# Rebasing the attention progress semaphore on the accumulator zeroing, and restating the FFN activation-buffer reuse wait

A Trainium2 kernel in raw Bass, reviewed for correctness before it was run.

## The reference

~~~python
import numpy as np
import jax
import jax.numpy as jnp
def _softmax(x, axis=-1):
    return jax.nn.softmax(x, axis=axis)
def _gelu(x):
    return jax.nn.gelu(x, approximate=True)
def _silu(x):
    return jax.nn.silu(x)
def _sigmoid(x):
    return jax.nn.sigmoid(x)
def _layernorm(x, axis=-1, eps=1e-05):
    m = jnp.mean(x, axis=axis, keepdims=True)
    v = jnp.var(x, axis=axis, keepdims=True)
    return (x - m) / jnp.sqrt(v + eps)
def _scatter_add(tgt, idx, src, axis=0):
    return tgt.at[idx].add(src)
def _segment_sum(src, seg, n):
    return jax.ops.segment_sum(src, seg, n)
kernel_name = 'mk_perceiver_d1_seqx_r2_522e7c'
def setup_inputs(seed: int=0):
    np.random.seed(seed)
    _w = jnp.asarray
    def _rec_inputs():
        import jax
        import jax.numpy as jnp
        _rk = jax.random.key(seed)
        x = -0.0002928 + 1 * jax.random.normal(jax.random.fold_in(_rk, 1), (1, 256, 512), jnp.float32)
        _lenS = 256 - jax.random.randint(jax.random.fold_in(_rk, 7), (1,), 0, max(1, 256 // 4) + 1, jnp.int32)
        _lenS2 = 25088 - jax.random.randint(jax.random.fold_in(_rk, 8), (1,), 0, max(1, 25088 // 4) + 1, jnp.int32)
        _ctx_1024P = jax.random.normal(jax.random.fold_in(_rk, 11), (1, 16, 512), jnp.float32)
        _ctx_1024c = jax.random.dirichlet(jax.random.fold_in(_rk, 511), 0.3 * jnp.ones((16,), jnp.float32), (1, 25088))
        _ctx_1024t = jnp.einsum('bsk,bkd->bsd', _ctx_1024c, _ctx_1024P)
        _ctx_1024t = _ctx_1024t * jax.lax.rsqrt(jnp.mean(jnp.square(_ctx_1024t)) + 1e-12) * 0.953939
        ctx_1024 = -1.39393e-06 + 0.999914 * (_ctx_1024t + 0.3 * jax.random.normal(jax.random.fold_in(_rk, 611), (1, 25088, 512), jnp.float32))
        return (x, ctx_1024)
    x, ctx_1024 = _rec_inputs()
    def _L0_xattn_setup():
        import jax, jax.numpy as jnp
        import numpy as np
        NUM_HEADS = 16
        EPS = 1e-05
        def _layernorm(x, gamma, beta):
            mu = jnp.mean(x, axis=-1, keepdims=True)
            var = jnp.var(x, axis=-1, keepdims=True)
            return (x - mu) * jax.lax.rsqrt(var + EPS) * gamma + beta
        key = jax.random.key(seed)
        ks = jax.random.split(key, 10)
        B, L, C = (1, 2048, 512)
        D = C // NUM_HEADS
        s = 0.02
        return {'q': jax.random.normal(ks[0], (B, L, C), dtype=jnp.float32), 'k': jax.random.normal(ks[1], (B, L, C), dtype=jnp.float32), 'v': jax.random.normal(ks[2], (B, L, C), dtype=jnp.float32), 'Wq': jax.random.normal(ks[3], (C, C), dtype=jnp.float32) * s, 'Wk': jax.random.normal(ks[4], (C, C), dtype=jnp.float32) * s, 'Wv': jax.random.normal(ks[5], (C, C), dtype=jnp.float32) * s, 'gq': jnp.ones((D,), jnp.float32), 'bq': jnp.zeros((D,), jnp.float32), 'gk': jnp.ones((D,), jnp.float32), 'bk': jnp.zeros((D,), jnp.float32), 'Wp': jax.random.normal(ks[6], (C, C), dtype=jnp.float32) * s, 'bp': jnp.zeros((C,), jnp.float32)}
    _L0_xattn_all = _L0_xattn_setup()
    _L0_xattn_in = {k: v for k, v in _L0_xattn_all.items() if k in ('Wq', 'Wk', 'Wv', 'gq', 'bq', 'gk', 'bk', 'Wp', 'bp')}
    del _L0_xattn_all
    def _L0_attn_setup():
        import jax, jax.numpy as jnp
        import numpy as np
        B, L, E, H = (1, 2048, 512, 16)
        D = E // H
        EPS = 1e-06
        key = jax.random.key(seed)
        k1, k2, k3 = jax.random.split(key, 3)
        x = jax.random.normal(k1, (B, L, E), dtype=jnp.float32)
        qkv_w = jax.random.normal(k2, (E, 3 * E), dtype=jnp.float32) / np.sqrt(E)
        qkv_b = jnp.zeros((3 * E,), dtype=jnp.float32)
        out_w = jax.random.normal(k3, (E, E), dtype=jnp.float32) / np.sqrt(E)
        out_b = jnp.zeros((E,), dtype=jnp.float32)
        return {'x': x, 'qkv_w': qkv_w, 'qkv_b': qkv_b, 'out_w': out_w, 'out_b': out_b}
    _L0_attn_all = _L0_attn_setup()
    _L0_attn_in = {k: v for k, v in _L0_attn_all.items() if k in ('qkv_w', 'qkv_b', 'out_w', 'out_b')}
    del _L0_attn_all
    def _L0_ffn_setup():
        import jax, jax.numpy as jnp
        import numpy as np
        B, S, H, F, E, K = (2, 1024, 512, 2048, 8, 2)
        def _ln(x, g, b, eps=1e-05):
            m = jnp.mean(x, axis=-1, keepdims=True)
            v = jnp.var(x, axis=-1, keepdims=True)
            return (x - m) / jnp.sqrt(v + eps) * g + b
        def _gelu(x):
            return jax.nn.gelu(x, approximate=False)
        key = jax.random.key(seed)
        ks = jax.random.split(key, 12)
        F2 = F // 2
        return {'hidden_states': jax.random.normal(ks[0], (B, S, H), jnp.float32), 'ln_g': jnp.ones((H,), jnp.float32), 'ln_b': jnp.zeros((H,), jnp.float32), 'router_w': jax.random.normal(ks[1], (H, E), jnp.float32) * 0.01, 'up_W': jax.random.normal(ks[2], (E, H, F), jnp.float32) * 0.02, 'up_b': jnp.zeros((E, F), jnp.float32), 'down_W': jax.random.normal(ks[3], (E, F, H), jnp.float32) * 0.02, 'down_b': jnp.zeros((E, H), jnp.float32), 'spec0_W': jax.random.normal(ks[4], (2, F, F), jnp.float32) * 0.02, 'spec0_b': jnp.zeros((2, F), jnp.float32), 'ln0_g': jnp.ones((2, F), jnp.float32), 'ln0_b': jnp.zeros((2, F), jnp.float32), 'spec1a_W': jax.random.normal(ks[5], (2, F, F2), jnp.float32) * 0.02, 'spec1a_b': jnp.zeros((2, F2), jnp.float32), 'spec1b_W': jax.random.normal(ks[6], (2, F2, F), jnp.float32) * 0.02, 'spec1b_b': jnp.zeros((2, F), jnp.float32), 'ln1_g': jnp.ones((2, F), jnp.float32), 'ln1_b': jnp.zeros((2, F), jnp.float32), 'spec2_W': jax.random.normal(ks[7], (2, F, F), jnp.float32) * 0.02, 'spec2_b': jnp.zeros((2, F), jnp.float32)}
    _L0_ffn_all = _L0_ffn_setup()
    _L0_ffn_in = {k: v for k, v in _L0_ffn_all.items() if k in ('ln_g', 'ln_b', 'router_w', 'up_W', 'up_b', 'down_W', 'down_b', 'spec0_W', 'spec0_b', 'ln0_g', 'ln0_b', 'spec1a_W', 'spec1a_b', 'spec1b_W', 'spec1b_b', 'ln1_g', 'ln1_b', 'spec2_W', 'spec2_b')}
    del _L0_ffn_all
    return {'x': x, 'ctx_1024': ctx_1024, 'L0_xattn_Wq': _L0_xattn_in['Wq'], 'L0_xattn_Wk': _L0_xattn_in['Wk'], 'L0_xattn_Wv': _L0_xattn_in['Wv'], 'L0_xattn_gq': _L0_xattn_in['gq'], 'L0_xattn_bq': _L0_xattn_in['bq'], 'L0_xattn_gk': _L0_xattn_in['gk'], 'L0_xattn_bk': _L0_xattn_in['bk'], 'L0_xattn_Wp': _L0_xattn_in['Wp'], 'L0_xattn_bp': _L0_xattn_in['bp'], 'L0_attn_qkv_w': _L0_attn_in['qkv_w'], 'L0_attn_qkv_b': _L0_attn_in['qkv_b'], 'L0_attn_out_w': _L0_attn_in['out_w'], 'L0_attn_out_b': _L0_attn_in['out_b'], 'L0_ffn_ln_g': _L0_ffn_in['ln_g'], 'L0_ffn_ln_b': _L0_ffn_in['ln_b'], 'L0_ffn_router_w': _L0_ffn_in['router_w'], 'L0_ffn_up_W': _L0_ffn_in['up_W'], 'L0_ffn_up_b': _L0_ffn_in['up_b'], 'L0_ffn_down_W': _L0_ffn_in['down_W'], 'L0_ffn_down_b': _L0_ffn_in['down_b'], 'L0_ffn_spec0_W': _L0_ffn_in['spec0_W'], 'L0_ffn_spec0_b': _L0_ffn_in['spec0_b'], 'L0_ffn_ln0_g': _L0_ffn_in['ln0_g'], 'L0_ffn_ln0_b': _L0_ffn_in['ln0_b'], 'L0_ffn_spec1a_W': _L0_ffn_in['spec1a_W'], 'L0_ffn_spec1a_b': _L0_ffn_in['spec1a_b'], 'L0_ffn_spec1b_W': _L0_ffn_in['spec1b_W'], 'L0_ffn_spec1b_b': _L0_ffn_in['spec1b_b'], 'L0_ffn_ln1_g': _L0_ffn_in['ln1_g'], 'L0_ffn_ln1_b': _L0_ffn_in['ln1_b'], 'L0_ffn_spec2_W': _L0_ffn_in['spec2_W'], 'L0_ffn_spec2_b': _L0_ffn_in['spec2_b']}
def reference(x, ctx_1024, L0_xattn_Wq, L0_xattn_Wk, L0_xattn_Wv, L0_xattn_gq, L0_xattn_bq, L0_xattn_gk, L0_xattn_bk, L0_xattn_Wp, L0_xattn_bp, L0_attn_qkv_w, L0_attn_qkv_b, L0_attn_out_w, L0_attn_out_b, L0_ffn_ln_g, L0_ffn_ln_b, L0_ffn_router_w, L0_ffn_up_W, L0_ffn_up_b, L0_ffn_down_W, L0_ffn_down_b, L0_ffn_spec0_W, L0_ffn_spec0_b, L0_ffn_ln0_g, L0_ffn_ln0_b, L0_ffn_spec1a_W, L0_ffn_spec1a_b, L0_ffn_spec1b_W, L0_ffn_spec1b_b, L0_ffn_ln1_g, L0_ffn_ln1_b, L0_ffn_spec2_W, L0_ffn_spec2_b):
    import jax
    import jax.numpy as jnp
    def _L0_xattn_ref(q, k, v, Wq, Wk, Wv, gq, bq, gk, bk, Wp, bp):
        import jax, jax.numpy as jnp
        import numpy as np
        NUM_HEADS = 16
        EPS = 1e-05
        def _layernorm(x, gamma, beta):
            mu = jnp.mean(x, axis=-1, keepdims=True)
            var = jnp.var(x, axis=-1, keepdims=True)
            return (x - mu) * jax.lax.rsqrt(var + EPS) * gamma + beta
        B, Lq, C = q.shape
        Lk = k.shape[1]
        H = NUM_HEADS
        D = C // H
        scale = D ** (-0.5)
        qh = (q @ Wq.T).reshape(B, Lq, H, D).transpose(0, 2, 1, 3)
        kh = (k @ Wk.T).reshape(B, Lk, H, D).transpose(0, 2, 1, 3)
        vh = (v @ Wv.T).reshape(B, Lk, H, D).transpose(0, 2, 1, 3)
        qh = _layernorm(qh, gq, bq) * scale
        kh = _layernorm(kh, gk, bk)
        attn = jax.nn.sigmoid(jnp.einsum('bhqd,bhkd->bhqk', qh, kh))
        x = jnp.einsum('bhqk,bhkd->bhqd', attn, vh)
        x = x.transpose(0, 2, 1, 3).reshape(B, Lq, C)
        return x @ Wp.T + bp
    def _L0_attn_ref(x, qkv_w, qkv_b, out_w, out_b):
        import jax, jax.numpy as jnp
        import numpy as np
        B, L, E, H = (1, 2048, 512, 16)
        D = E // H
        EPS = 1e-06
        b, l, e = x.shape
        qkv = x @ qkv_w + qkv_b
        q, k, v = jnp.split(qkv, 3, axis=-1)
        q = q.reshape(b, l, H, D).transpose(0, 2, 1, 3)
        k = k.reshape(b, l, H, D).transpose(0, 2, 1, 3)
        v = v.reshape(b, l, H, D).transpose(0, 2, 1, 3)
        q_prime = jax.nn.elu(q) + 1.0
        k_prime = jax.nn.elu(k) + 1.0
        kv_prod = jnp.einsum('bhld,bhle->bhlde', k_prime, v)
        kv_cumsum = jnp.cumsum(kv_prod, axis=2)
        context = jnp.einsum('bhld,bhlde->bhle', q_prime, kv_cumsum)
        k_cumsum = jnp.cumsum(k_prime, axis=2)
        norm = jnp.einsum('bhld,bhld->bhl', q_prime, k_cumsum)
        output = context / (norm[..., None] + EPS)
        output = output.transpose(0, 2, 1, 3).reshape(b, l, e)
        return output @ out_w + out_b
    def _L0_ffn_ref(hidden_states, ln_g, ln_b, router_w, up_W, up_b, down_W, down_b, spec0_W, spec0_b, ln0_g, ln0_b, spec1a_W, spec1a_b, spec1b_W, spec1b_b, ln1_g, ln1_b, spec2_W, spec2_b):
        import jax, jax.numpy as jnp
        import numpy as np
        B, S, H, F, E, K = (2, 1024, 512, 2048, 8, 2)
        def _ln(x, g, b, eps=1e-05):
            m = jnp.mean(x, axis=-1, keepdims=True)
            v = jnp.var(x, axis=-1, keepdims=True)
            return (x - m) / jnp.sqrt(v + eps) * g + b
        def _gelu(x):
            return jax.nn.gelu(x, approximate=False)
        b, s, h = hidden_states.shape
        x = hidden_states.reshape(-1, h)
        nx = _ln(x, ln_g, ln_b)
        logits = nx @ router_w
        probs = jax.nn.softmax(logits, axis=-1)
        _, idx = jax.lax.top_k(probs, K)
        mask = jnp.sum(jax.nn.one_hot(idx, probs.shape[-1], dtype=probs.dtype), axis=1)
        w = probs * mask
        w = w / jnp.sum(w, axis=-1, keepdims=True)
        h1 = _gelu(jnp.einsum('th,ehf->etf', nx, up_W) + up_b[:, None, :])
        i0 = jnp.array([0, 4])
        i1 = jnp.array([1, 5])
        i2 = jnp.array([2, 6])
        s0 = _gelu(_ln(jnp.einsum('etf,efg->etg', h1[i0], spec0_W) + spec0_b[:, None, :], ln0_g[:, None, :], ln0_b[:, None, :]))
        t1 = _gelu(jnp.einsum('etf,efg->etg', h1[i1], spec1a_W) + spec1a_b[:, None, :])
        s1 = _ln(jnp.einsum('etg,egf->etf', t1, spec1b_W) + spec1b_b[:, None, :], ln1_g[:, None, :], ln1_b[:, None, :])
        s2 = _gelu(jnp.einsum('etf,efg->etg', h1[i2], spec2_W) + spec2_b[:, None, :])
        h2 = h1.at[i0].set(s0).at[i1].set(s1).at[i2].set(s2)
        out_e = jnp.einsum('etf,efh->eth', h2, down_W) + down_b[:, None, :]
        y = jnp.einsum('eth,te->th', out_e, w) + x
        return y.reshape(hidden_states.shape)
    x = x + _L0_xattn_ref(_layernorm(x, axis=-1), ctx_1024, ctx_1024, L0_xattn_Wq, L0_xattn_Wk, L0_xattn_Wv, L0_xattn_gq, L0_xattn_bq, L0_xattn_gk, L0_xattn_bk, L0_xattn_Wp, L0_xattn_bp)
    x = x + _L0_attn_ref(_layernorm(x, axis=-1), L0_attn_qkv_w, L0_attn_qkv_b, L0_attn_out_w, L0_attn_out_b)
    x = x + _L0_ffn_ref(_layernorm(x, axis=-1), L0_ffn_ln_g, L0_ffn_ln_b, L0_ffn_router_w, L0_ffn_up_W, L0_ffn_up_b, L0_ffn_down_W, L0_ffn_down_b, L0_ffn_spec0_W, L0_ffn_spec0_b, L0_ffn_ln0_g, L0_ffn_ln0_b, L0_ffn_spec1a_W, L0_ffn_spec1a_b, L0_ffn_spec1b_W, L0_ffn_spec1b_b, L0_ffn_ln1_g, L0_ffn_ln1_b, L0_ffn_spec2_W, L0_ffn_spec2_b)
    return x
_drawn_inputs = setup_inputs
def setup_inputs(seed=0):
    import zlib
    import numpy as np
    out = dict(_drawn_inputs(seed))
    spreads = {'L0_xattn_gq': (1.0, 0.2),
     'L0_xattn_bq': (0.0, 0.39),
     'L0_xattn_gk': (1.0, 0.2),
     'L0_xattn_bk': (0.0, 0.1),
     'L0_xattn_bp': (0.0, 0.8),
     'L0_attn_qkv_b': (0.0, 0.8),
     'L0_attn_out_b': (0.0, 0.8),
     'L0_ffn_ln_g': (1.0, 0.6),
     'L0_ffn_ln_b': (0.0, 0.8),
     'L0_ffn_up_b': (0.0, 0.8),
     'L0_ffn_down_b': (0.0, 0.8),
     'L0_ffn_spec0_b': (0.0, 0.1),
     'L0_ffn_ln0_g': (1.0, 0.2),
     'L0_ffn_ln0_b': (0.0, 0.1),
     'L0_ffn_spec1a_b': (0.0, 0.8),
     'L0_ffn_spec1b_b': (0.0, 0.8),
     'L0_ffn_ln1_g': (1.0, 0.6),
     'L0_ffn_ln1_b': (0.0, 0.8),
     'L0_ffn_spec2_b': (0.0, 0.8)}
    factors = {'L0_attn_qkv_w': 8.0,
     'L0_attn_out_w': 8.0,
     'L0_ffn_router_w': 8.0,
     'L0_ffn_up_W': 8.0,
     'L0_ffn_down_W': 8.0,
     'L0_ffn_spec1a_W': 8.0,
     'L0_ffn_spec1b_W': 8.0,
     'L0_ffn_spec2_W': 8.0}
    for name, (base, spread) in spreads.items():
        noise = np.random.default_rng([zlib.crc32(name.encode()), seed]).standard_normal(out[name].shape)
        drawn = base * np.exp(spread * noise) if base else spread * noise
        out[name] = jnp.asarray(drawn.astype(out[name].dtype))
    for name, factor in factors.items():
        out[name] = (out[name] * factor).astype(out[name].dtype)
    return out
~~~

## The kernel before

This version passed the check below.

Parts that the change does not touch are left out, as marked.

~~~python
from contextlib import ExitStack
import concourse.bass as bass
from concourse import mybir
TOK, C, H, D = 256, 512, 16, 32
NK = 25088
P = 128
TT, CT = TOK // P, C // P
KT = NK // P
HG = P // D
NG = H // HG
F, E, HALVES = 2048, 8, 2
FT = F // P
UNROLL = 4
CHUNK = 2048
WR = 4
RAW = 2
LAYERS = [
    ("up0", "gelu", 4, "xn", "h1", 0, False),
    ("spec0", "norm", 16, "h1", "pre", 0, True),
    ("up1", "gelu", 4, "xn", "h1", 1, False),
    ("down0", "down", 16, "h2", "y", 0, False),
    ("spec1a", "gelu", 16, "h1", "h2", 1, False),
# ... lines 23 to 30 left out
OUT_TILES = {"up0": 16, "up1": 16, "up2": 16, "up3": 16, "spec0": 16, "spec1a": 8, "spec1b": 16,
             "spec2": 16, "down0": 0, "down1": 0, "down2": 0, "down3": 0}
NORM_OUT = {"spec0": "h2", "spec1b": "h1"}
NORM_AFTER = {"up1": "spec0", "up2": "spec1b"}
def layer_chunks(name, kt):
    return (E // HALVES) if name.startswith("down") else OUT_TILES[name] * kt * P // CHUNK
NORMS = ["spec0", "spec1b"]
CHUNKS = {n: layer_chunks(n, kt) for n, _, kt, *_ in LAYERS}
CHUNKS_HALF = sum(CHUNKS.values())
TILES_HALF = sum(OUT_TILES.values())
EARLY = {n: max(0, OUT_TILES[n] - CHUNKS[n]) for n in CHUNKS}
EARLY_HALF = sum(EARLY.values())
CHUNK_BASE, FILL_BASE, EARLY_BASE, STAGE_BASE, GATED_BASE = {}, {}, {}, {}, {}
# ... lines 44 to 54 left out
GATED_HALF = _gated
SOURCE = {"spec0": "up0", "spec1a": "up1", "spec1b": "spec1a", "spec2": "up2",
          "down0": "spec0", "down1": "spec1b", "down2": "spec2", "down3": "up3"}
COLS, BIAS_COLS = {}, 0
# ... lines 59 to 62 left out
BIAS = {"up0": ("up_b", 0), "up1": ("up_b", 1), "up2": ("up_b", 2), "up3": ("up_b", 3),
        "spec0": ("spec0_b", 0), "spec1a": ("spec1a_b", 0), "spec1b": ("spec1b_b", 0),
        "spec2": ("spec2_b", 0)}
def perceiver_block(nc, a, out, NKT=KT):
    f32, f32r = mybir.dt.float32, mybir.dt.float32r
    ALU, ACT, AX = mybir.AluOpType, mybir.ActivationFunctionType, mybir.AxisListType.X
    nq = (NKT - 4) // UNROLL
    life = ExitStack()
    with life:
        def sb(name, shape, dt=f32, scope=life):
            return scope.enter_context(nc.sbuf_tensor(name, shape, dt))
        def ps(name, shape, scope):
            return scope.enter_context(nc.psum_tensor(name, shape, f32))
        def sem(name):
            return life.enter_context(nc.semaphore(name))
# ... lines 78 to 125 left out
        mid = ExitStack()
        o_t = sb("o_t", [P, NG, TOK], f32, mid)
        wp = sb("wp", [P, CT, C], f32, mid)
        qkv_w = sb("qkv_w", [P, CT, 3 * C], f32, mid)
# ... lines 130 to 134 left out
        v_one = sb("v_one", [P, TT, H, D + 1], f32, mid)
        qk_t = sb("qk_t", [P, 2, NG, TOK], f32, mid)
        mid_t = sb("mid_t", [P, CT, TOK], f32, mid)
        causal = sb("causal", [P, TOK + P], f32, mid)
# ... lines 139 to 169 left out
        def as_rows(t):
            return t.rearrange("p a b -> p (a b)").rearrange("p (t c) -> p t c", t=TT)
        nx_t, nx, r_b = pre[:, 0:CT], as_rows(pre[:, 8:12]), as_rows(pre[:, 12:16])
        lnv, r_a = as_rows(sq[0][:]), as_rows(sq[1][:])
# ... lines 174 to 179 left out
        t_made, kt_made = sem("t_made"), sem("kt_made")
        s_made, probs_made, av_made = sem("s_made"), sem("probs_made"), sem("av_made")
        v_copied = sem("v_copied")
        w_in = [sem(f"w_in{i}") for i in range(RAW)]
        w_hi_made, w_lo_made, w_used = sem("w_hi_made"), sem("w_lo_made"), sem("w_used")
        f_made = sem("f_made")
        f_read = sem("f_read")
# ... lines 187 to 192 left out
        done = sem("done")
        def wait(eng, s, v):
            if not isinstance(v, int) or v > 0:
                eng.wait_ge(s, v)
        def n_of(it, r, per=1, more=0):
            if isinstance(it, int):
                return per * (4 * it + r) + more
            return it * (4 * per) + (per * r + more)
        def at(half, per_half, q, per_q, more):
            v = half * per_half + more
            return v if isinstance(q, int) and q == 0 else v + q * per_q
        def one(t, i):
            return t[:, i] if isinstance(i, int) else t[:, bass.ds(i, 1)].rearrange("p o t -> p (o t)")
        def per_row(ap2, n):
            return ap2.unsqueeze(2).to_broadcast([ap2.shape[0], ap2.shape[1], n])
        def repeat(ap2, n):
            return ap2.unsqueeze(1).to_broadcast([ap2.shape[0], n, ap2.shape[1]])
        def quads(eng, name, kt):
            n = layer_chunks(name, kt) // 4
            if n == 1:
                yield 0
            else:
                with eng.Fori(0, n) as q:
                    yield q
        block = life.enter_context(nc.Block())
        @block.sync
        def _(sp):
            for name, dst in (("x", x), ("wq", wq), ("wk", wk), ("wv", wv), ("head_vecs", head_vecs)):
                sp.dma_start(dst[:], a[name]).then_inc(once(name + "_in"), 16)
            def load_ctx(it, r):
                wait(sp, ctx_lo_made, n_of(it, r, 1, -3))
                t = n_of(it, r)
                tile = a["ctx"][t] if isinstance(t, int) else \
                    a["ctx"][bass.ds(t, 1)].rearrange("o p n -> (o p) n")
                sp.dma_start(raw[r][:].rearrange("p a b -> p (a b)"), tile).then_inc(raw_in[r], 16)
            for r in range(4):
                load_ctx(0, r)
            for i in range(RAW):
                sp.dma_start(w_raw[i][:], a["w"][i]).then_inc(w_in[i], 16)
            with sp.Fori(1, NKT // 4) as it:
                for r in range(4):
                    load_ctx(it, r)
            sp.wait_ge(av_made, NG * NKT)
            for name, dst in (("wp", wp), ("bias_rows", rows), ("qkv_w", qkv_w), ("out_w", out_w)):
                sp.dma_start(dst[:], a[name]).then_inc(once(name + "_in"), 16)
            sp.wait_ge(once("x2_made"), 1)
            for name, dst in (("ln_rows", lnv), ("router_w", router_w), ("down_b", down_b),
                              ("bias_cols", vec)):
                sp.dma_start(dst[:], a[name]).then_inc(once(name + "_in"), 16)
            with sp.Fori(1, HALVES * CHUNKS_HALF // RAW) as it:
                for i in range(RAW):
                    sp.wait_ge(w_lo_made, it * RAW + (i - RAW + 1))
                    sp.dma_start(w_raw[i][:], a["w"][bass.ds(it * RAW + i, 1)]
                                 .rearrange("o p n -> (o p) n")).then_inc(w_in[i], 16)
            sp.wait_ge(once("result"), 1)
            sp.dma_start(out, x[:]).then_inc(done, 16)
            sp.wait_ge(done, 16)
        @block.gpsimd
        def _(pool):
            g = nc.gpsimd
            own, count = sem("pool_own"), [0]
            def link(ins):
                count[0] += 1
                ins.then_inc(own, 1)
                pool.wait_ge(own, count[0])
            def deviations(n, tag):
                pool.wait_ge(once(tag + "_var"), 1)
# ... lines 260 to 273 left out
            for i in range(2):
                link(g.memset(k_hl[i][:], 0.0))
                link(g.memset(k_hl[i][:, :, 0:3:2, D - 1:D], 1.0))
            g.memset(zeros[:], 0.0).then_inc(once("zeros_made"), 1)
            deviations(TT, "x")
            deviations(TT * H, "q")
            def low_part(it, r):
                pool.wait_ge(ctx_hi_made, n_of(it, r, 1, 1))
                wait(pool, v_made, n_of(it, r, 1, -1))
                g.tensor_tensor(ctx_lo[r % 2][:], raw[r % 4][:], ctx_hi[r % 2][:].bitcast(f32),
                                ALU.subtract).then_inc(ctx_lo_made, 1)
            def deviation(it, r):
# ... lines 286 to 288 left out
                pool.wait_ge(k_var_made, n_of(it, r, 1, 1))
                wait(pool, k_normed, n_of(it, r))
                g.tensor_tensor(k_var[:, 2], k_var[:, 1], neg_half[:].to_broadcast([P, H]), ALU.pow)\
                    .then_inc(k_dev_made, 1)
# ... lines 293 to 302 left out
            step(nq, 2)
            step(nq, 3, last=True)
            pool.wait_ge(once("attention_done"), 1)
            link(g.memset(causal[:], 1.0))
# ... lines 307 to 321 left out
            def low_tiles(half, dst, base):
                def make(q):
                    for i in range(4):
                        pool.wait_ge(h_hi_made, at(half, TILES_HALF, q, 4, base + i + 1))
                        hi, lo = (one(t, q * 4 + i) for t in hid[dst])
                        g.tensor_tensor(lo, stage[i][:], hi.bitcast(f32), ALU.subtract)\
                            .then_inc(h_made, 1)
                return make
            with pool.Fori(0, HALVES) as half:
                for name, kind, kt, src, dst, e, last in LAYERS:
                    if kind == "gelu":
                        make = low_tiles(half, dst, STAGE_BASE[name])
                        with pool.Fori(0, OUT_TILES[name] // 4) as q:
                            make(q)
                    if name in NORM_AFTER:
                        norm = NORM_AFTER[name]
                        pool.wait_ge(var_copied, half * 2 + (NORMS.index(norm) + 1))
                        g.tensor_tensor(moment[:, 1], moment[:, 1],
                                        neg_half[:].to_broadcast([P, TOK]), ALU.pow)\
                            .then_inc(dev_made, 1)
                        make = low_tiles(half, NORM_OUT[norm], STAGE_BASE[norm])
                        with pool.Fori(0, FT // 4) as q:
                            make(q)
        @block.scalar
        def _(act):
            s = nc.scalar
            def sigmoid(it, r, grp):
                act.wait_ge(s_made, n_of(it, r, NG, grp + 1))
                wait(act, av_made, n_of(it, r, NG, grp - 3))
                s.activation(probs[grp][:], s_ps[:], ACT.Sigmoid).then_inc(probs_made, 1)
            def square(it, r):
                act.wait_ge(k_made, n_of(it, r, 1, 1))
                wait(act, k_sum_made, n_of(it, r))
                s.activation(k_sq[:].rearrange("p h d -> p (h d)"), kv_ps[:, 0], ACT.Square,
                             scale=float(D) ** -0.5).then_inc(k_sq_made, 1)
            def step(it, r, first=False, last=False):
                if not first:
                    if not (isinstance(it, int) and 4 * it + r == 1):
                        sigmoid(it, r - 2, 3)
                    sigmoid(it, r - 1, 0)
                if not last:
                    square(it, r)
                if not first:
                    sigmoid(it, r - 1, 1)
                    sigmoid(it, r - 1, 2)
            step(0, 0, first=True)
            step(0, 1)
            with act.Fori(0, nq) as it:
                for r in range(2, 6):
                    step(it, r)
            step(nq, 2)
            step(nq, 3)
            step(nq, 4, last=True)
            sigmoid(nq, 3, 3)
            act.wait_ge(once("qk_min_made"), 1)
            s.activation(qk_min[:], qk_min[:], ACT.Exp).then_inc(once("qk_exp"), 1)
            act.wait_ge(once("logits_less_max"), 1)
            s.activation(rt[:, 1], rt[:, 0], ACT.Exp).then_inc(once("router_exp"), 1)
            act.sem_inc(f_read, 4)
            act.wait_ge(once("bias_cols_in"), 16)
            def high(half, q, base, i):
                act.wait_ge(w_in[i % RAW], at(half, 8 * CHUNKS_HALF, q, 32, 8 * base + 16 * (i // 2 + 1)))
                act.wait_ge(w_used, at(half, CHUNKS_HALF, q, 4, base + i + 1))
                s.activation(w_hi[i][:], w_raw[i % RAW][:], ACT.Copy).then_inc(w_hi_made, 1)
            def column(key, half, q, per_q, more):
                first, per = COLS[key]
                i = at(half, per, q, per_q, first + more)
                return vec[:, i:i + 1] if isinstance(i, int) else vec[:, bass.ds(i, 1)]
            with act.Fori(0, HALVES) as half:
                for i in range(4):
                    high(half, 0, 0, i)
                for name, kind, kt, src, dst, e, last in LAYERS:
                    if kind == "down" and name == LAYERS[-1][0]:
                        continue
                    per = OUT_TILES[name] // layer_chunks(name, kt)
                    for q in quads(act, name, kt):
                        for i in range(4):
                            for j in range(per):
                                n = i * per + j
                                slot = n % 4
                                if j < per - 1:
                                    act.wait_ge(f_made, at(half, EARLY_HALF, q, 4 * (per - 1),
                                                           EARLY_BASE[name] + i * (per - 1) + j + 1))
                                else:
                                    act.wait_ge(w_used, at(half, CHUNKS_HALF, q, 4,
                                                           CHUNK_BASE[name] + i + 1 + 4))
                                bias = column(BIAS[name][0], half, q, 4 * per, BIAS[name][1] * FT + n)
                                if kind == "gelu":
                                    act.wait_ge(h_made, at(half, TILES_HALF, q, 4 * per,
                                                           STAGE_BASE[name] + n + 1))
                                    s.activation(stage[slot][:], f_ps[:, slot, 0:TOK], ACT.Gelu,
                                                 bias=bias).then_inc(f_read, 1)
                                else:
                                    s.activation(one(pre, q * (4 * per) + n if not isinstance(q, int)
                                                     else n), f_ps[:, slot, 0:TOK],
                                                 ACT.Identity, bias=bias).then_inc(f_read, 1)
                            high(half, q, CHUNK_BASE[name] + 4, i)
                    if name in NORM_AFTER:
                        norm = NORM_AFTER[name]
                        k0 = NORMS.index(norm)
                        for k in range(4):
                            act.wait_ge(centred, half * 8 + (4 * k0 + k + 1))
                            act.wait_ge(sq_used, half * 8 + (4 * k0 + k + 1))
                            s.activation(sq[k % 2][:], pre[:, 4 * k:4 * k + 4], ACT.Square)\
                                .then_inc(sq_made, 1)
                        with act.Fori(0, 4) as q:
                            act.wait_ge(scaled, at(half, 8, q, 1, 4 * k0 + 1))
                            for i in range(4):
                                act.wait_ge(h_made, at(half, TILES_HALF, q, 4, STAGE_BASE[norm] + i + 1))
                                s.activation(stage[i][:], one(pre, q * 4 + i),
                                             ACT.Gelu if k0 == 0 else ACT.Identity,
# ... lines 433 to 436 left out
        def _(dve):
            v = nc.vector
            own, count = sem("dve_own"), [0]
            def link(ins):
                count[0] += 1
                ins.then_inc(own, 1)
                dve.wait_ge(own, count[0])
                return ins
            def layernorm(dst, src, cen, sqr, eps, tag):
                n, w = dst.shape[1], dst.shape[2]
# ... lines 447 to 465 left out
            for c in range(CT):
                wk_ps = (t_ps[:, c % 2] if c < 2 else
                         o_ps[:, 2 * (c % 2):2 * (c % 2) + 2].rearrange("p g t -> p (g t)"))
                link(v.tensor_copy(wk_hi[:, c], wk_ps))
                link(v.tensor_tensor(wk_lo[:, c], wk_ps, wk_hi[:, c].bitcast(f32), ALU.subtract))
# ... lines 471 to 483 left out
            link(v.tensor_tensor(tmp[:, :, 0:D - 1], qn[:, :, 0:D - 1],
                                 qn[:, :, D - 1:D].to_broadcast([P, TT * H, D - 1]), ALU.subtract))
            link(v.tensor_copy(tmp[:, :, D - 1], stat[:, 0, 0:TT * H]))
            parts = q_parts[:].rearrange("p t h a d -> p (t h) a d")
            link(v.tensor_copy(parts[:, :, 0].bitcast(f32r), tmp))
            link(v.tensor_tensor(parts[:, :, 2], tmp, parts[:, :, 0], ALU.subtract))
            link(v.tensor_copy(parts[:, :, 1], parts[:, :, 0]))
            v.tensor_copy(parts[:, :, 3], parts[:, :, 2]).then_inc(once("q_split"), 1)
            for grp in range(NG):
                dve.wait_ge(once("q_turned"), grp + 1)
                v.tensor_copy(q4[:, HG * grp:HG * grp + HG], s_ps[:]).then_inc(once("q4_made"), 1)
            def high_part(it, r):
                if isinstance(it, int):
                    dve.wait_ge(raw_in[r % 4], 16 * (it + r // 4 + 1))
                else:
                    dve.wait_ge(raw_in[r % 4], it * 16 + 16 * (r // 4 + 1))
                wait(dve, v_made, n_of(it, r, 1, -1))
                v.tensor_copy(ctx_hi[r % 2][:], raw[r % 4][:]).then_inc(ctx_hi_made, 1)
            def copy_turned(it, r, grp):
                dve.wait_ge(t_made, n_of(it, r, NG, grp + 1))
                wait(dve, s_made, n_of(it, r, NG, grp - 3))
                v.tensor_copy(kT[grp][:], t_ps[:, grp % 2]).then_inc(kt_made, 1)
            def copy_values(it, r):
                dve.wait_ge(v_made, n_of(it, r, 1, 1))
                wait(dve, av_made, n_of(it, r, NG, -NG))
                v.tensor_copy(v_sb[r % 2][:], kv_ps[:, 1]).then_inc(v_copied, 1)
            def sum_squares(it, r):
                dve.wait_ge(k_sq_made, n_of(it, r, 1, 1))
                v.tensor_reduce(k_var[:, 0], k_sq[:], AX, ALU.add).then_inc(k_sum_made, 1)
            def normalise(it, r):
                dve.wait_ge(k_dev_made, n_of(it, r, 1, 1))
                keys = kv_ps[:, 0].rearrange("p (h d) -> p h d", h=H)[:, :, 0:D - 1]
                v.tensor_tensor(k_n[:], keys, per_row(k_var[:, 2], D - 1), ALU.mult)\
                    .then_inc(k_normed, 1)
                dve.wait_ge(k_normed, n_of(it, r, 1, 1))
                hi, lo = (k_hl[r % 2][:, :, i:i + 3:2, 0:D - 1] for i in range(2))
                twice = k_n[:].unsqueeze(2).to_broadcast([P, H, 2, D - 1])
                wait(dve, t_made, n_of(it, r, NG, -NG))
                v.tensor_copy(hi.bitcast(f32r), twice).then_inc(k_hi_made, 1)
                dve.wait_ge(k_hi_made, n_of(it, r, 1, 1))
                v.tensor_tensor(lo, twice, hi, ALU.subtract).then_inc(k_split, 1)
            def step(it, r, first=False, last=False):
                if not first:
                    copy_turned(it, r - 1, 0)
                    copy_values(it, r - 1)
                if not last:
                    high_part(it, r + 1)
                if not first:
                    copy_turned(it, r - 1, 1)
                sum_squares(it, r)
                if not first:
                    copy_turned(it, r - 1, 2)
                normalise(it, r)
                if not first:
                    copy_turned(it, r - 1, 3)
            high_part(0, 0)
            step(0, 0, first=True)
            step(0, 1)
            with dve.Fori(0, nq) as it:
                for r in range(2, 6):
                    step(it, r)
            step(nq, 2)
            step(nq, 3, last=True)
            copy_turned(nq, 3, 0)
            copy_values(nq, 3)
            for grp in range(1, NG):
                copy_turned(nq, 3, grp)
            dve.wait_ge(av_made, NG * NKT)
            v.tensor_copy(o_t[:], o_ps[:]).then_inc(once("attention_done"), 1)
            dve.wait_ge(once("cross_made"), 1)
            dve.wait_ge(once("bias_rows_in"), 16)
            link(v.tensor_tensor(x[:], x[:], pm[:, 0:TT], ALU.add))
            link(v.tensor_tensor(x[:], x[:], repeat(rows[:, 0], TT), ALU.add))
            layernorm(xn[:], x[:], mid_a[:], mid_b[:], 1e-5, "x1")
            dve.sem_inc(once("x1n_made"), 1)
            dve.wait_ge(once("x1n_turned"), 1)
            v.tensor_copy(mid_t[:], po[:, 0:2].rearrange("p a (b c) -> p (a b) c", b=2))\
                .then_inc(once("x1_t_made"), 1)
            for i in range(TT):
                dve.wait_ge(once("qkv_made"), i + 1)
                last = link(v.tensor_tensor(qkv[:, i], pm[:, 0:3].rearrange("p a b -> p (a b)"),
                                            rows[:, 2:5].rearrange("p a b -> p (a b)"), ALU.add))
                dve.sem_inc(once("qkv_copied"), 1)
            v.tensor_scalar(qk_min[:], qkv[:, :, 0:2 * C], 0.0, None, ALU.min)\
                .then_inc(once("qk_min_made"), 1)
            link(v.tensor_scalar(qk_max[:], qkv[:, :, 0:2 * C], 0.0, None, ALU.max))
            dve.wait_ge(once("mid_consts"), 1)
            for i in range(TT):
                link(v.tensor_copy(v_one[:, i, :, 0:D],
                                   qkv[:, i, 2 * C:3 * C].rearrange("p (h d) -> p h d", h=H)))
            dve.wait_ge(once("qk_exp"), 1)
            v.tensor_tensor(qk_max[:], qk_max[:], qk_min[:], ALU.add).then_inc(once("qk_made"), 1)
# ... lines 576 to 579 left out
            for h in range(H):
                dve.wait_ge(once("lin_scores"), h + 1)
                wait(dve, once("lin_used"), h - 3)
                v.tensor_tensor(masked[h % 4][:], pm[:, h % 4, 0:TOK + P], causal[:], ALU.mult)\
                    .then_inc(once("lin_masked"), 1)
# ... lines 585 to 645 left out
            def low(half, q, base, i):
                dve.wait_ge(w_hi_made, at(half, CHUNKS_HALF, q, 4, base + i + 1))
                v.tensor_tensor(w_lo[i][:], w_raw[i % RAW][:], w_hi[i][:].bitcast(f32), ALU.subtract)\
                    .then_inc(w_lo_made, 1)
            def high_tile(half, q, per_q, name, dst, e, last, n, gates_before):
                if name in NORMS:
                    dve.wait_ge(applied, at(half, 2 * FT, q, per_q, FT * e + n + 1))
                else:
                    dve.wait_ge(f_read, at(half, TILES_HALF, q, per_q, FILL_BASE[name] + n + 1 + 4))
                tile = stage[n % 4][:]
                if last:
                    v.tensor_tensor(tile, tile, one(gate, half * (E // 2) + e), ALU.mult)\
                        .then_inc(gated, 1)
                    dve.wait_ge(gated, at(half, GATED_HALF, q, per_q, gates_before + n + 1))
                i = n if isinstance(q, int) else q * per_q + n
                v.tensor_copy(one(hid[dst][0], i), tile).then_inc(h_hi_made, 1)
            def free(half, dst, name):
                order = [l[0] for l in LAYERS]
                k = order.index(name)
                readers = [l[0] for l in LAYERS if l[3] == dst]
                before = [n for n in readers if order.index(n) < k]
                if before:
                    end = CHUNK_BASE[before[-1]] + CHUNKS[before[-1]]
                else:
                    end = CHUNK_BASE[readers[-1]] + CHUNKS[readers[-1]] - CHUNKS_HALF
                dve.wait_ge(w_used, half * CHUNKS_HALF + (4 + end))
            with dve.Fori(0, HALVES) as half:
                for i in range(4):
                    low(half, 0, 0, i)
                for name, kind, kt, src, dst, e, last in LAYERS:
                    if kind == "down" and name == LAYERS[-1][0]:
                        continue
                    per = OUT_TILES[name] // layer_chunks(name, kt)
                    for q in quads(dve, name, kt):
                        if kind == "gelu":
                            free(half, dst, name)
                        for i in range(4):
                            if kind == "gelu":
                                for j in range(per):
                                    high_tile(half, q, 4 * per, name, dst, e, last, i * per + j,
                                              GATED_BASE.get(name))
                            low(half, q, CHUNK_BASE[name] + 4, i)
                    if kind == "norm":
                        k0 = NORMS.index(name)
                        dve.wait_ge(mean_made, half * 2 + (k0 + 1))
                        v.tensor_copy(moment[:, 0], m_ps[:, 0, 0:TOK]).then_inc(mean_copied, 1)
                        dve.wait_ge(mean_copied, half * 2 + (k0 + 1))
                        for k in range(4):
                            part = pre[:, 4 * k:4 * k + 4]
                            v.tensor_tensor(part, part, repeat(moment[:, 0], 4), ALU.subtract)\
                                .then_inc(centred, 1)
                    if name in NORM_AFTER:
# ... lines 698 to 707 left out
                        with dve.Fori(0, 4) as q:
                            free(half, NORM_OUT[norm], name)
                            for i in range(4):
                                high_tile(half, q, 4, norm, NORM_OUT[norm], k0, True, i,
                                          GATED_BASE[norm])
            link(v.tensor_tensor(x[:], x[:], xn[:], ALU.add))
            dve.wait_ge(w_used, 4 + HALVES * CHUNKS_HALF)
            v.tensor_tensor(x[:], x[:], y_ps[:], ALU.add).then_inc(once("result"), 1)
        @block.tensor
        def _(pe):
            t = nc.tensor
            def turn_rows(dst, src_rows):
                for i in range(TT):
                    for c in range(CT):
                        ins = t.transpose(dst(c, i), src_rows[:, i, c * P:(c + 1) * P], ident[:])
                return ins
            pe.wait_ge(once("consts"), 1)
            pe.wait_ge(once("wk_in"), 16)
            for c in range(CT):
                for b in range(CT):
                    dst = (t_ps[:, c % 2, b * P:(b + 1) * P] if c < 2 else
                           o_ps[:, 2 * (c % 2) + b // 2, (b % 2) * P:(b % 2 + 1) * P])
                    ins = t.matmul(dst, wk[:, b, c * P:(c + 1) * P], centre[:], start=True, stop=True)
            ins.then_inc(once("wk_centred"), 1)
            pe.wait_ge(once("xn_made"), 1)
            turn_rows(lambda c, i: s_ps[:, c, i * P:(i + 1) * P], xn).then_inc(once("xn_turned"), 1)
            pe.wait_ge(once("x_t_made"), 1)
            pe.wait_ge(once("wq_in"), 16)
            for i in range(TT):
                for c in range(CT):
                    ins = t.matmul(kv_ps[:, i], x_t[:, c, i * P:(i + 1) * P], wq[:, c],
                                   start=(c == 0), stop=(c == CT - 1))
            ins.then_inc(once("q_made"), 1)
            pe.wait_ge(once("q_split"), 1)
            for grp in range(NG):
                wait(pe, once("q4_made"), grp)
                for h in range(HG):
                    for i in range(TT):
                        ins = t.transpose(s_ps[:, h, i * P:(i + 1) * P],
                                          q_parts[:, i, HG * grp + h].rearrange("p a d -> p (a d)"),
                                          ident[:])
                ins.then_inc(once("q_turned"), 1)
            pe.wait_ge(once("zeros_made"), 1)
            pe.wait_ge(once("wk_split"), 1)
            for i in range(2):
                t.matmul(o_ps[:, 2 * i:2 * i + 2].rearrange("p g t -> p (g t)"), zeros[:, 0:P], zeros[:],
                         start=True, stop=True)
            pe.wait_ge(once("wv_split"), 1)
            pe.wait_ge(once("q4_made"), NG)
            def project(it, r, which, c, n):
                hi, lo = ((wk_hi, wk_lo), (wv_hi, wv_lo))[which]
                left, right = ((ctx_hi, hi), (ctx_lo, hi), (ctx_hi, lo))[n]
                ins = t.matmul(kv_ps[:, which], left[r % 2][:, c], right[:, c],
                               start=(c == 0 and n == 0), stop=(c == CT - 1 and n == 2))
                if c == CT - 1 and n == 2:
                    ins.then_inc((k_made, v_made)[which], 1)
            def projection(it, r, first, last):
                for m in range(first, last):
                    if m == 0:
                        pe.wait_ge(ctx_lo_made, n_of(it, r, 1, 1))
                        wait(pe, k_normed, n_of(it, r))
                    if m == 12:
                        wait(pe, v_copied, n_of(it, r))
                    project(it, r, m // 12, m % 12 // 3, m % 3)
            def turn_keys(it, r, grp):
                if grp == 0:
                    pe.wait_ge(k_split, n_of(it, r, 1, 1))
                wait(pe, kt_made, n_of(it, r, NG, grp - 1))
                for h in range(HG):
                    parts = k_hl[r % 2][:, HG * grp + h].rearrange("p a d -> p (a d)")
                    ins = t.transpose(t_ps[:, grp % 2, h * P:(h + 1) * P], parts, ident[:])
                ins.then_inc(t_made, 1)
            def scores(it, r, grp):
                pe.wait_ge(kt_made, n_of(it, r, NG, grp + 1))
                wait(pe, probs_made, n_of(it, r, NG, grp))
                for h in range(HG):
                    ins = t.matmul(s_ps[:, h], kT[grp][:, h * P:(h + 1) * P], q4[:, HG * grp + h],
                                   start=True, stop=True)
                ins.then_inc(s_made, 1)
            def attend(it, r, grp):
                pe.wait_ge(probs_made, n_of(it, r, NG, grp + 1))
                pe.wait_ge(v_copied, n_of(it, r, 1, 1))
                for h in range(HG):
                    ins = t.matmul(o_ps[D * h:D * h + D, grp], v_sb[r % 2][:, P * grp + D * h:P * grp + D * h + D],
                                   probs[grp][:, h], start=False, stop=False, skip_group_check=True)
                ins.then_inc(av_made, 1)
            SPLIT = (0, 8, 14, 19, 24)
            def step(it, r, project_it=True):
                second = isinstance(it, int) and 4 * it + r == 1
                for q in range(4):
# ... lines 798 to 835 left out
            for i in range(TT):
                wait(pe, once("qkv_copied"), i)
                for k in range(3):
                    for c in range(CT):
# ... lines 840 to 843 left out
            for k in range(2):
                for i in range(TT):
                    for grp in range(NG):
                        first = (grp % 2) * TOK + i * P
                        ins = t.transpose(pm[:, 2 * k + grp // 2, first:first + P],
                                          qk_max[:, i, k * C + grp * P:k * C + (grp + 1) * P], ident[:])
                ins.then_inc(once("qk_turned"), 1)
            def lin_scores(h):
                grp, first = h // HG, D * (h % HG)
                q, k = (qk_t[first:first + D, i, grp] for i in range(2))
                pe.wait_ge(once("qk_t_made"), 2)
                wait(pe, once("lin_masked"), h - 3)
                t.matmul(pm[:, h % 4, 0:TOK], k[:, 0:P], q, start=True, stop=True)
                t.matmul(pm[:, h % 4, TOK:TOK + P], k[:, P:TOK], q[:, P:TOK], start=True, stop=True)\
                    .then_inc(once("lin_scores"), 1)
            def lin_values(h):
                pe.wait_ge(once("lin_masked"), h + 1)
                m, first = masked[h % 4], (h % 8) * (D + 1)
                out_of = [po[:, 2 * i + h // 8, first:first + D + 1] for i in range(TT)]
                t.matmul(out_of[0], m[:, 0:P], v_one[:, 0, h], start=True, stop=True)
                t.matmul(out_of[1], m[:, P:TOK], v_one[:, 0, h], start=True, stop=False)
                t.matmul(out_of[1], m[:, TOK:TOK + P], v_one[:, 1, h], start=False, stop=True)\
                    .then_inc(once("lin_used"), 1)
# ... lines 867 to 903 left out
            for i in range(TT):
                ins = t.matmul(y_ps[:, i], gate_t[:, i * P:(i + 1) * P], down_b[:], start=True, stop=True)
            ins.then_inc(w_used, 4)
            pe.sem_inc(sq_used, 2)
            pe.wait_ge(once("gates_copied"), 2)
            with pe.Fori(0, HALVES) as half:
                for name, kind, kt, src, dst, e, last in LAYERS:
# ... lines 911 to 918 left out
                    for q in quads(pe, name, kt):
                        for i in range(4):
                            pe.wait_ge(w_lo_made, at(half, CHUNKS_HALF, q, 4, CHUNK_BASE[name] + i + 1))
                            if kind == "down":
                                hi, lo = (w[i][:].rearrange("p (f n) -> p f n", f=4) for w in (w_hi, w_lo))
# ... lines 924 to 930 left out
                            for j in range(per):
# ... lines 932 to 943 left out
                                if j < per - 1:
                                    ins.then_inc(f_made, 1)
                            ins.then_inc(w_used, 1)
                    if kind == "norm":
                        k0 = NORMS.index(name)
# ... lines 949 to 961 left out
def kernel(**inputs):
# ... lines 963 to 1010 left out
    given = {k: nc.dram_tensor(k + "_dram", v.shape, mybir.dt.from_np(v.dtype), kind="ExternalInput").ap()
             for k, v in arrays.items()}
    out = nc.dram_tensor("out_dram", (P, TT, C), mybir.dt.float32, kind="ExternalOutput").ap()
# ... lines 1014 to 1017 left out
~~~

## The change

The matmuls that clear the attention accumulator now raise `av_made` by `NG`, so the semaphore starts one tile ahead. Every consumer's threshold moves up by the same `NG`, so the first sigmoids and the value copy of tile 1 wait on a real positive count instead of skipping. In the FFN, `free` states its no-earlier-reader case as `half * end + 4`. The first half then waits for the initial credit of four, and the second half waits for the previous half's last reader, with no threshold below zero.

~~~diff
--- before.py
+++ after.py
@@ -231,9 +231,9 @@
                 sp.dma_start(w_raw[i][:], a["w"][i]).then_inc(w_in[i], 16)
             with sp.Fori(1, NKT // 4) as it:
                 for r in range(4):
                     load_ctx(it, r)
-            sp.wait_ge(av_made, NG * NKT)
+            sp.wait_ge(av_made, NG * (NKT + 1))
             for name, dst in (("wp", wp), ("bias_rows", rows), ("qkv_w", qkv_w), ("out_w", out_w)):
                 sp.dma_start(dst[:], a[name]).then_inc(once(name + "_in"), 16)
             sp.wait_ge(once("x2_made"), 1)
             for name, dst in (("ln_rows", lnv), ("router_w", router_w), ("down_b", down_b),
@@ -346,9 +346,9 @@
         def _(act):
             s = nc.scalar
             def sigmoid(it, r, grp):
                 act.wait_ge(s_made, n_of(it, r, NG, grp + 1))
-                wait(act, av_made, n_of(it, r, NG, grp - 3))
+                act.wait_ge(av_made, n_of(it, r, NG, grp + 1))
                 s.activation(probs[grp][:], s_ps[:], ACT.Sigmoid).then_inc(probs_made, 1)
             def square(it, r):
                 act.wait_ge(k_made, n_of(it, r, 1, 1))
                 wait(act, k_sum_made, n_of(it, r))
@@ -504,9 +504,9 @@
                 wait(dve, s_made, n_of(it, r, NG, grp - 3))
                 v.tensor_copy(kT[grp][:], t_ps[:, grp % 2]).then_inc(kt_made, 1)
             def copy_values(it, r):
                 dve.wait_ge(v_made, n_of(it, r, 1, 1))
-                wait(dve, av_made, n_of(it, r, NG, -NG))
+                wait(dve, av_made, n_of(it, r, NG))
                 v.tensor_copy(v_sb[r % 2][:], kv_ps[:, 1]).then_inc(v_copied, 1)
             def sum_squares(it, r):
                 dve.wait_ge(k_sq_made, n_of(it, r, 1, 1))
                 v.tensor_reduce(k_var[:, 0], k_sq[:], AX, ALU.add).then_inc(k_sum_made, 1)
@@ -547,9 +547,9 @@
             copy_turned(nq, 3, 0)
             copy_values(nq, 3)
             for grp in range(1, NG):
                 copy_turned(nq, 3, grp)
-            dve.wait_ge(av_made, NG * NKT)
+            dve.wait_ge(av_made, NG * (NKT + 1))
             v.tensor_copy(o_t[:], o_ps[:]).then_inc(once("attention_done"), 1)
             dve.wait_ge(once("cross_made"), 1)
             dve.wait_ge(once("bias_rows_in"), 16)
             link(v.tensor_tensor(x[:], x[:], pm[:, 0:TT], ALU.add))
@@ -666,9 +666,11 @@
                 before = [n for n in readers if order.index(n) < k]
                 if before:
                     end = CHUNK_BASE[before[-1]] + CHUNKS[before[-1]]
                 else:
-                    end = CHUNK_BASE[readers[-1]] + CHUNKS[readers[-1]] - CHUNKS_HALF
+                    end = CHUNK_BASE[readers[-1]] + CHUNKS[readers[-1]]
+                    dve.wait_ge(w_used, half * end + 4)
+                    return
                 dve.wait_ge(w_used, half * CHUNKS_HALF + (4 + end))
             with dve.Fori(0, HALVES) as half:
                 for i in range(4):
                     low(half, 0, 0, i)
@@ -749,10 +751,11 @@
                 ins.then_inc(once("q_turned"), 1)
             pe.wait_ge(once("zeros_made"), 1)
             pe.wait_ge(once("wk_split"), 1)
             for i in range(2):
-                t.matmul(o_ps[:, 2 * i:2 * i + 2].rearrange("p g t -> p (g t)"), zeros[:, 0:P], zeros[:],
-                         start=True, stop=True)
+                ins = t.matmul(o_ps[:, 2 * i:2 * i + 2].rearrange("p g t -> p (g t)"), zeros[:, 0:P],
+                               zeros[:], start=True, stop=True)
+            ins.then_inc(av_made, NG)
             pe.wait_ge(once("wv_split"), 1)
             pe.wait_ge(once("q4_made"), NG)
             def project(it, r, which, c, n):
                 hi, lo = ((wk_hi, wk_lo), (wv_hi, wv_lo))[which]
~~~

## The check

The check is the build for the chip, then a run in the instruction-level simulator with its race detector on. The run must end, and the outputs must be finite and agree with the reference within bounds. The ways it can end:

A. it passes
B. a data race: two accesses to the same memory (SBUF, PSUM or DRAM) that nothing orders, a PSUM bank conflict among them
C. a semaphore race: a wait that different increments can meet, or an increment or clear that is not ordered with a wait and can change what the wait sees
D. deadlock or hang: instructions wait on each other for ever, whether the build finds the cycle, the simulator stops, or the run times out
E. NaN or inf turns up in an output or on the way
F. wrong values: finite, but they differ from the reference by more than the check allows
G. a read of memory that was never written or still holds another tile's data, or an access out of bounds
H. the build refuses the kernel: no space, an operand or instruction that the hardware rules do not allow, or a check of the builder such as low-precision accumulation
I. the chip stops the program with an error

## The review, before the run

**`av_made` counts.** `HG` = 128/32 = 4 and `NG` = 16/4 = 4. The only producer is TensorE. It adds 4 once, through `ins.then_inc(av_made, NG)` on the second zeroing matmul, then 1 per `attend`. After tile T, group g, the value is 4 + 4T + g + 1. The final value is 4 + 4·196 = 788. Each visible consumer moves by exactly 4:
- `sigmoid`: `grp - 3` becomes `grp + 1`. For tile 1, group 0 the old wait was 1 and the new one is 5, both meaning `attend(0,0,0)`. This still protects `probs[grp]` from overwrite before the previous tile's `attend`.
- `copy_values`: `-NG` becomes 0. Tile T waits for 4T, so tiles up to T-2 are attended, which is what the two `v_sb` buffers need. T=0 is still skipped by `wait`. T=1 now waits for 4, met by the zeroing.
- The SP wait before the `wp` loads and the DVE wait before `o_t` both use `NG * (NKT + 1)` = 788, the last `attend`.

A consumer left unshifted would be released one tile early. None is visible. The omitted part of the PE `step` belongs to the producer itself, and GpSimd uses `attention_done`.

**Early deadlock.** `sigmoid(0,0,0..3)` now waits for 1..4 instead of skipping. The zeroing precedes every `project` and `scores` in PE program order. Its own waits, `zeros_made` and `wk_split`, come from GpSimd and DVE set-up that needs no sigmoid. It is complete before any `s_made`, so there is no cycle.

**The increment itself.** The zeroing matmul carried no other increment. A PE increment of 4 already exists in `ins.then_inc(w_used, 4)`. Matmuls complete in order, so putting it on the second of the two covers both. The names `ins` and `av_made` are both in scope.

**Semaphore race.** All `av_made` increments come from one in-order engine, so each threshold names one event. The same holds for `w_used`.

**PSUM.** The `o_ps` zeroing is still ordered after DVE's reads of the same banks by `wk_split`. `attend` accumulates later on the same engine. Nothing moved.

**`free`.** This deserves the least trust, because the formula changed shape. `CHUNKS_HALF` is 80, taking `spec1b` as reading the eight tiles of `spec1a`. In the no-earlier-reader branch:
- half 0: the old threshold was 4 + end - 80, at most 4. The new one is 4.
- half 1: the old threshold was 80 + 4 + end - 80 = end + 4. The new one is end + 4, identical.

So no ordering is lost, and half 0 is at least as strict. `half * end` would be wrong for a third half, but `HALVES` is 2.

Could waiting for 4 in half 0 hang? PE raises `w_used` by 4 before its FFN loop. DVE first runs `low(half, 0, 0, i)` for four chunks, each waiting for `w_hi_made`. ScalarE's `high` waits for `w_used` at 1, 2, 3, 4 for those chunks. By the time DVE reaches `free`, the count is already at least 4. In half 1, end + 4 is reached by half 0's last reader, which waits on nothing from half 1.

The early `return` skips only the shared wait. The branch with an earlier reader is untouched. Multiplying `half` by a plain integer is already used for several constants.

**Layouts, dtypes, numerics.** No shape, operand, tile or arithmetic changes. Values can differ only if ordering breaks, and it does not.

Remaining risk is an unshifted `av_made` wait in omitted lines, or a register limit from the new multiplier.

A 94%, B 1.5%, C 1%, D 1.5%, E 0.3%, F 0.7%, G 0.3%, H 0.6%, I 0.1%

Forecast: A

## The result

The version passed the check.

## Which parts matter

Each of these was run through the same check:

- the change without its part at lines 235 to 235 (from `sp.wait_ge(av_made, NG * NKT)`) of the kernel before: failed with a data race ("RaceCondition: Single-core race (core 0) / WRITE(bias_rows) without proper synchronization with prior op READ(q4) which is PE instruction #14143, but this WRITE is only synchronized with PE instructions through #14142. The current op is SDMA packets on HWDGE queue of SP (qSPDynamicHW) engines 0,1,2,3,4,5,6,7,8,9,10,11,12,13,14,15 (#204 on engine 0). / Prior Instruction I-5350 :  PE Matmult wait:S[probs_made]>=781 out=[dt.float32@s_ps_set:[[1024, 128], [1, 256]]] in=[dt.float32r@q4_set+1024:[[4096, 128], [1, 256]], dt.float32r@kT1_set:[[512, 128], [1, 128")
- the change without its part at lines 350 to 350 (from `wait(act, av_made, n_of(it, r, NG, grp - 3))`) of the kernel before: passed the check
- the change without its part at lines 753 to 754 (from `t.matmul(o_ps[:, 2 * i:2 * i + 2].rearrange("p g t -> p (g t)"), zeros`) of the kernel before: deadlocked ("DeadlockException: Deadlock detected! / simulate(): machine quiescent with 35 timeline(s) still parked — deadlock: /   core 0 I-190: parked on SemWait { wait: SyncWait { sync_type: semaphore, id: 109, ant_name: Some("k_sum_made"), wait_mode: sem_ge_imm, wait_value: Some(2), wait_reg: None }, receive_overhead_ns: 35 }")

## Why

**The accounting.** `NG` = 16/4 = 4. The zeroing matmuls raise `av_made` by 4 through `ins.then_inc(av_made, NG)`, and each `attend` adds 1. After tile T, group g, the count is 4 + 4T + g + 1, and it ends at 4 + 4·196 = 788. All increments come from TensorE.

**The SP loads.** `sp.wait_ge(av_made, NG * (NKT + 1))` asks for 788, which is `attend` of tile 195, group 3. That `attend` waits for `probs_made` 784. The last `sigmoid` supplies it after waiting for `s_made` 784, so every read of `q4` in `scores` is over. The run that kept `NG * NKT` waits for 784, reached by `attend` of tile 194, group 3. It failed with a data race: the load's write of `bias_rows` was not ordered after a matmul's read of `q4` in the same memory. The reported matmul waits for `probs_made` 781 = 4·195 + 1, so it is `scores` of tile 195, group 1. Being one tile short is exactly what broke it.

**The producer.** Without the increment on the zeroing matmul, the run deadlocked.
- On ScalarE, `step(0, 1)` reaches `sigmoid(0, 0, 0)` before `square(0, 1)`. That sigmoid waits for `av_made` 1.
- On TensorE, the first increment would then come from `attend(0, 0, 0)`. It waits for `probs_made` 1, which only that sigmoid raises.
- With ScalarE held there, `square(0, 1)` never raises `k_sq_made` to 2. VectorE's `sum_squares(0, 1)` then never raises `k_sum_made` to 2.

The printed waiter, parked on `k_sum_made` 2, is downstream of that cycle. Its own line does not appear in the printed code as far as can be told. ScalarE's wait for 2 lies behind the blocked sigmoid, and part of GpSimd's `deviation` is left out.

In the full change the zeroing stands before all `project`, `scores` and `attend` calls. Its waits, `zeros_made` and `wk_split`, are for set-up work. The first four sigmoids therefore find the count at 4 or more.

**The sigmoid wait.** Restoring `grp - 3` while the producer starts at 4 passed. That wait then covers only `attend(T-2, g)`, one tile too few for `probs[grp]`, yet nothing raced. The likely reason is `s_made`: `scores(T, g)` comes after `attend(T-1, g)` in TensorE's order, so the first wait already covers it. The SP race supports this for group 1 of the last tile. The wait for 784, `attend(194, 3)`, covered TensorE through #14142, and the unsynchronised instruction, `scores(195, 1)`, was #14143. The `step` that sets this order is mostly left out, so the reason is an inference.

**The other shifted consumers.** `copy_values` moves from `-NG` to 0, so tile T waits for 4T, meaning tiles through T-2 are attended. That matches two `v_sb` buffers. The copy to `o_t` waits for 788. Leaving either one unshifted was not run. For `o_t`, 784 would let VectorE read `o_ps` before the last tile is counted as added.

**`free`.** For a destination with no earlier reader, the old threshold was 4 + `end` - `CHUNKS_HALF` in half 0 and 4 + `end` in half 1. The new `half * end + 4` gives 4 and 4 + `end`. Half 1 is identical, and half 0 is no weaker because `end` cannot exceed `CHUNKS_HALF`. The 4 is raised by `ins.then_inc(w_used, 4)` before TensorE's loop over halves. No run without this part is shown. The full pass and the algebra carry it for `HALVES` = 2; in a third half it would wait for too little wherever `end` is below `CHUNKS_HALF`.

## On a chip

The Trainium skill's front page says compute semaphores increment by 1, while the zeroing matmul now adds 4; the earlier `ins.then_inc(w_used, 4)` already relied on the same thing, and no run on a chip is shown for either. That the increment on the second zeroing matmul covers the first rests on the TensorE page, which says matmuls complete in program order.

## The review in hindsight

The verdict was right. The step that decided it was to write the count after each `attend` as 4 + 4T + g + 1 and test every consumer against it, including the final 788. The statement "A consumer left unshifted would be released one tile early" was borne out at the SP wait, where the run with 784 raced. The check that the zeroing precedes all sigmoid-dependent work was the right deadlock question, and the run without the increment shows why it mattered.

One claim was true but incomplete. Of the sigmoid wait the review said "This still protects `probs[grp]` from overwrite before the previous tile's `attend`." With that wait left one tile short, the run still passed, so something else appears to give that protection too. The line just above it, `act.wait_ge(s_made, n_of(it, r, NG, grp + 1))`, was the candidate to examine. The review did not separate waits that carry an ordering from waits that repeat one.

## What to carry to other kernels

When a semaphore is given a starting offset, write the count after each increment as a formula and check every consumer against it, above all the final waits that free memory for another tensor: here such a wait left one tile short was reported as a data race. Check also that the new starting increment comes before everything that now waits for a positive count; without it the first waiter and the first producer held each other. Ask of each wait whether another wait already implies it, because a redundant one can be wrong and still pass.
